# A change to a kernel

A Trainium2 kernel in Tile. Each change is traced through the code before it is run; then its result is given, and at the end why.

## The inputs

From the reference program:

~~~python
kernel_name = 'mk_metaformer_d4_conv_nhwc128_228c95'
~~~

The reference program's inputs, by name, type and shape:

~~~text
x: float32 [4, 64, 128, 128]
L0_conv_k_spec: float32 [1, 8, 16, 9, 2]
L0_conv_k_sw: float32 [1, 8]
L0_conv_k_sb: float32 [8]
L0_conv_q_spec: float32 [1, 8, 16, 9, 2]
L0_conv_q_sw: float32 [1, 8]
L0_conv_q_sb: float32 [8]
L0_conv_v_spec: float32 [1, 8, 16, 9, 2]
L0_conv_v_sw: float32 [1, 8]
L0_conv_v_sb: float32 [8]
L0_conv_p_spec: float32 [8, 1, 32, 17, 2]
L0_conv_p_sw: float32 [8, 1]
L0_conv_p_sb: float32 [1]
L0_conv_m1_spec: float32 [1, 1, 32, 17, 2]
L0_conv_m1_sw: float32 [1, 1]
L0_conv_m1_sb: float32 [1]
L0_conv_m2_spec: float32 [1, 1, 32, 17, 2]
L0_conv_m2_sw: float32 [1, 1]
L0_conv_m2_sb: float32 [1]
L0_conv_n1_g: float32 [1]
L0_conv_n1_b: float32 [1]
L0_conv_an_g: float32 [1]
L0_conv_an_b: float32 [1]
L0_conv_n2_g: float32 [1]
L0_conv_n2_b: float32 [1]
L0_conv_mo_g: float32 [1]
L0_conv_mo_b: float32 [1]
L0_ffn_W: float32 [128, 128]
L0_ffn_V: float32 [128, 128]
L0_ffn_gamma: float32 [128]
L0_ffn_beta: float32 [128]
L1_conv_enc_w: float32 [256, 128]
L1_conv_enc_b: float32 [256]
L1_conv_dec_w: float32 [128, 256]
L1_conv_dec_b: float32 [128]
L1_ffn_router_w: float32 [128, 8]
L1_ffn_router_b: float32 [8]
L1_ffn_expert_w: float32 [8, 128, 128]
L1_ffn_expert_b: float32 [8, 128]
L2_conv_ln_g: float32 [64]
L2_conv_ln_b: float32 [64]
L2_conv_in_proj_w: float32 [256, 64]
L2_conv_conv_w: float32 [128, 1, 4]
L2_conv_conv_b: float32 [128]
L2_conv_x_proj_w: float32 [36, 128]
L2_conv_dt_proj_w: float32 [128, 4]
L2_conv_dt_proj_b: float32 [128]
L2_conv_A_log: float32 [128, 16]
L2_conv_D: float32 [128]
L2_conv_out_proj_w: float32 [64, 128]
L2_conv_fc1_w: float32 [512, 128]
L2_conv_fc1_b: float32 [512]
L2_conv_fc2_w: float32 [128, 512]
L2_conv_fc2_b: float32 [128]
L2_ffn_W: float32 [128, 128]
L2_ffn_V: float32 [128, 128]
L2_ffn_gamma: float32 [128]
L2_ffn_beta: float32 [128]
L3_conv_gcn_weight: float32 [1024, 1024]
L3_conv_gcn_bias: float32 [1024]
L3_conv_gcn_q_w: float32 [256, 1024]
L3_conv_gcn_q_b: float32 [256]
L3_conv_gcn_k_w: float32 [256, 1024]
L3_conv_gcn_k_b: float32 [256]
L3_conv_gcn_v_w: float32 [1024, 1024]
L3_conv_gcn_v_b: float32 [1024]
L3_conv_q_w: float32 [256, 1024]
L3_conv_q_b: float32 [256]
L3_conv_k_w: float32 [256, 1024]
L3_conv_k_b: float32 [256]
L3_conv_v_w: float32 [1024, 1024]
L3_conv_v_b: float32 [1024]
L3_ffn_gate_w: float32 [64, 128]
L3_ffn_gate_b: float32 [64]
L3_ffn_weight1: float32 [64, 129, 512]
L3_ffn_weight2: float32 [64, 513, 128]
~~~

## The kernel

This version passes the check below. Parts that the changes do not touch are left out, as marked.

~~~python
import math
from contextlib import ExitStack
import numpy as np
import concourse.bass as bass
import concourse.tile as tile
from concourse import mybir
from concourse.masks import make_identity
F32 = mybir.dt.float32
I32 = mybir.dt.int32
U32 = mybir.dt.uint32
I8, I16 = mybir.dt.int8, mybir.dt.int16
U8 = mybir.dt.uint8
# ... lines 13 to 18 left out
P = 128
B, H, W, C = 4, 64, 128, 128
NI = B * H
KR = 49
KH = 64 + KR
class Env:
    def __init__(self, ctx, tc):
        self.tc, self.nc = tc, tc.nc
        nc = self.nc
        pool = ctx.enter_context(tc.tile_pool(name="env", bufs=1))
        self.cells = pool
        self.scratch = ctx.enter_context(tc.tile_pool(name="scratch", bufs=4))
        self.ident = pool.tile([P, P], F32, name="ident")
# ... lines 32 to 38 left out
class Plan:
    ENGINES = {"pe": "PE", "act": "Activation", "dve": "DVE", "pool": "Pool"}
    def __init__(self, bufs, turns=""):
        self.bufs, self.steps, self.users, self.last = bufs, [], [], {}
        self.turns = {n: [] for n in turns.split()}
    def block(self, keep=""):
        self.last = {n: self.last[n] for n in keep.split()}
    def step(self, engine, us, reads, writes, fn, new="", late=0.0):
# ... lines 47 to 70 left out
    def emit(self):
# ... lines 72 to 98 left out
        while left:
# ... lines 100 to 112 left out
            for h in holds:
                name = self.users[h][0]
                held = live.setdefault(name, [])
                if len(held) >= self.bufs.get(name, 1 << 30):
                    held.remove(min(
                        (g for g in held if all(end[u] is not None for u in self.users[g][1])),
                        key=lambda g: max(end[u] for u in self.users[g][1]),
# ... lines 120 to 237 left out
def l0_conv(env, x, out, tscr, prm, cst):
    nc, tc = env.nc, env.tc
    KCH = ((0, 11), (11, 22), (22, 32))
    with ExitStack() as ctx:
# ... lines 242 to 258 left out
        with ExitStack() as mctx:
# ... lines 260 to 346 left out
            with tc.tile_pool(name="l0w", bufs=1) as wp:
# ... lines 348 to 363 left out
                    one = wp.tile([1, 2, 144], F32, name="one")
# ... lines 365 to 393 left out
                er, ei, pr, pi = em8[:, 0], em8[:, 1], p[:, :, 0], p[:, :, 1]
# ... lines 395 to 415 left out
            def attention(g, c32, ghigh, acol):
# ... lines 417 to 494 left out
                for (k0, k1), o in zip(KCH, po):
                    u = o[:, 0 : k1 - k0, :]
                    nc.vector.tensor_copy(om[:, 0, k0:k1, 0:17], u[:, :, 0:17])
                    nc.scalar.copy(om[:, 0, k0:k1, 32:49], u[:, :, 17:34])
                    nc.vector.tensor_copy(om[:, 1, k0:k1, 0:17], u[:, :, 17:34])
                    nc.scalar.mul(om[:, 1, k0:k1, 32:49], u[:, :, 0:17], -1.0)
# ... lines 501 to 504 left out
                for r in range(2):
                    for k0 in range(0, 32, 4):
                        pt = psum.tile([KR, 4, P], F32, name="p1")
                        for j in range(4):
                            nc.tensor.transpose(pt[:, j, :], om[:, r, k0 + j, :], env.ident)
                        lc = bp.tile([KR, 4, P], F32, name="lc")
                        (nc.scalar.copy if (k0 // 4) % 2 else nc.vector.tensor_copy)(lc, pt)
                        nc.gpsimd.dma_start(modes[g][:, 32 * r + k0 : 32 * r + k0 + 4, :], lc)
                pt = psum.tile([P, P], F32, name="p1")
                nc.tensor.transpose(pt, ah, env.ident)
                nc.vector.scalar_tensor_tensor(mix[g], pt, acol, env.ident, ALU.mult, ALU.add)
# ... lines 516 to 553 left out
def l0_mixer(env, x, out, tscr, mix, modes, fx, k, sc):
    nc, tc = env.nc, env.tc
    NB, HB, DEEP = 16, 8, 3
    V, S, T = nc.vector, nc.scalar, nc.tensor
    with tc.tile_pool(name="l0y", bufs=1) as yp, tc.tile_pool(name="l0m", bufs=DEEP) as sb, tc.tile_pool(name="l0s", bufs=DEEP) as sm, tc.tile_pool(
        name="l0mp", bufs=2, space=PSUM
    ) as psum, tc.tile_pool(name="l0mq", bufs=1, space=PSUM) as ps1:
# ... lines 561 to 583 left out
        def image_stats(v, src, at, tag, par):
# ... lines 585 to 597 left out
            def dev():
                v["d"] = d = sm.tile([P, NB, 2], F32, name="d")
                V.tensor_sub(d, v["st"][:, :, :, 1], ps.unsqueeze(2).to_broadcast([P, NB, 2]))
                V.tensor_mul(d, d, d)
                V.scalar_tensor_tensor(d, v["st"][:, :, :, 2], 1.0 / 64, d, ALU.mult, ALU.add)
            def mu():
                v["mu"] = small("mu")
                S.copy(v["mu"], ps)
# ... lines 606 to 613 left out
        def spectral(v, src, tag, n, at, par):
# ... lines 615 to 622 left out
            def keep(j):
                def f():
                    S.copy(v["yl"][:, j : j + 4, :], v["p1", j][:, :, 0:64])
# ... lines 626 to 639 left out
            def weigh():
                t = v["p2"]
                v["m"] = sb.tile([KH, 4, HB, 32], F32, name="m", bufs=1)
                wr = k[n + "_w0"].unsqueeze(1).to_broadcast([KH, 2 * HB, 32])
                wi = k[n + "_w1"].unsqueeze(1).to_broadcast([KH, HB, 32])
# ... lines 645 to 657 left out
            def total():
                V.tensor_mul(v["sq"], v["sq"], k["gw"].unsqueeze(1).to_broadcast([KH, HB, 32]))
# ... lines 660 to 669 left out
        def inverse(v, name, modes_of, put, put_us, reads, use, use_us, uses, writes, new=""):
            def quarter(t0):
# ... lines 672 to 692 left out
                for h in range(2):
                    step("dve", use_us, "pb " + uses, writes(t0), lambda h=h: use(h * HB + t0, w["pb"][h]),
# ... lines 695 to 708 left out
        def tokens(g):
# ... lines 710 to 716 left out
            def quarter(c0):
# ... lines 718 to 722 left out
                def keep():
                    eng = S.copy if (c0 // 4) % 2 else V.tensor_copy
# ... lines 725 to 730 left out
        def block(g, y, made, s0, par):
# ... lines 732 to 743 left out
            inverse(
                v, "lo", lambda q, t: v["lo"][q : q + KR, :, t],
                lambda q, t0, gt, pa: S.copy(gt[q : q + 64], pa[q : q + 64]), 1.2, "",
# ... lines 747 to 836 left out
        for g in range(2):
            for n, s0 in enumerate(range(0, P, NB)):
                block(g, *made[g], s0, (8 * g + n) % DEEP)
                if g == n == 0:
                    made.append(tokens(1))
        E = mybir.EngineType
        with tc.manual_schedule(engines={E.PE, E.Activation, E.DVE, E.Pool}):
            plan.emit()
RNN_L, RNN_K, RNN_TOL = 64, 16, 1e-6
def l1_constants():
    return {"l1c_rowend": np.asarray(ROW0[1:] + [1 << 20], np.float32),
            "l1c_diag": np.ascontiguousarray(np.diag(np.arange(1, W + 1)).reshape(W * W), np.int32)}
def rnn_inputs(env, x, xn, gram):
    nc, tc = env.nc, env.tc
    V, S, T, G = nc.vector, nc.scalar, nc.tensor, nc.gpsimd
    NB, DEEP = 16, 2
    with tc.tile_pool(name="rs", bufs=DEEP) as sb, tc.tile_pool(name="rp", bufs=3, space=PSUM) as psum:
# ... lines 854 to 856 left out
        def block(b, l0):
# ... lines 858 to 903 left out
            def turn(j0, w):
                def f():
                    w["pt"] = psum.tile([P, 4, P], F32, name="pt")
                    for j in range(4):
                        T.matmul(w["pt"][:, j, :], v["xl"][:, j0 + j, 0:C], env.ident, start=True, stop=True)
# ... lines 909 to 920 left out
            for j0 in range(0, NB, 4):
# ... lines 922 to 932 left out
                step("act", 0.6, "pt", "", lambda j0=j0, w=w: S.copy(xn[:, l0 + j0 : l0 + j0 + 4, b, :], w["pt"]))
# ... lines 934 to 937 left out
        with tc.manual_schedule(engines={En.PE, En.Activation, En.DVE, En.Pool}):
            plan.emit()
def rnn_ffn(env, x, out, w, vt, gamma, beta):
    nc, tc = env.nc, env.tc
    L, NCH = RNN_L, H * W // RNN_L
    xv, ov = (t.rearrange("(b h) w c -> b (h w) c", b=B).rearrange("b (k l) c -> b k l c", l=L) for t in (x, out))
    with tc.tile_pool(name="rc", bufs=1) as cp:
# ... lines 945 to 958 left out
        with tc.tile_pool(name="rg", bufs=1, space=PSUM) as gp, tc.tile_pool(name="ru", bufs=1) as up:
            pw = gp.tile([P, P], F32, name="pw")
            nc.tensor.transpose(pw, w_sb, env.ident)
            nc.scalar.copy(wt, pw)
# ... lines 963 to 971 left out
            nc.tensor.transpose(pm, mo[:, C : C + 1], env.ident)
# ... lines 973 to 976 left out
            nc.tensor.matmul(pc, env.ident, mo[:, 0:C], start=True, stop=False)
# ... lines 978 to 985 left out
            ones = up.tile([P, 1], F32, name="ones")
            nc.vector.memset(ones, 1.0)
            nc.tensor.matmul(mv[:, 1:2], wq, ones, start=True, stop=True)
# ... lines 989 to 998 left out
            nc.tensor.transpose(pw, w_sb, env.ident)
            nc.scalar.copy(wt, pw)
# ... lines 1001 to 1004 left out
        ) as zp, tc.tile_pool(name="rt", bufs=3, space=PSUM) as tp:
# ... lines 1006 to 1023 left out
            def recurrence():
                xt, state = None, start
                def give(t, done):
                    pt = tp.tile([P, B, C], F32, name="pt")
                    for b in range(B):
                        nc.tensor.matmul(pt[:, b, :], done[:, b, :], env.ident, start=True, stop=True)
# ... lines 1030 to 1045 left out
            with tc.manual_schedule(engines={En.PE, En.Activation, En.DVE}):
# ... lines 1047 to 1054 left out
            nc.tensor.transpose(pm, m, env.ident)
# ... lines 1056 to 1066 left out
def pair_chunks(t, half, flip):
    n = t.shape[1]
    v = t.rearrange("p (a s b) -> p a s b", s=2, b=half)
# ... lines 1070 to 1072 left out
    if half >= SORT_CH:
        for a in range(n // (2 * half)):
            for b in range(0, half, SORT_CH):
                out.append((lo[:, a : a + 1, b : b + SORT_CH], hi[:, a : a + 1, b : b + SORT_CH]))
    else:
        m = SORT_CH // half
        for a in range(0, n // (2 * half), m):
            out.append((lo[:, a : a + m, :], hi[:, a : a + m, :]))
# ... lines 1081 to 1090 left out
def l1_sort(env, dscr, pk, ties):
# ... lines 1092 to 1094 left out
    with tc.tile_pool(name="sk", bufs=1) as kp, tc.tile_pool(name="st", bufs=3) as sb:
        for g in range(2):
            key = kp.tile([P, n], F32, name="key")
            idx = kp.tile([P, n], I16, name="idx")
            for q in range(0, n, n // 4):
                nc.sync.dma_start(key[:, q : q + n // 4], dscr[g * P : g * P + P, q : q + n // 4])
            nc.vector.memset(key[:, 0 :: W + 1], 0.0)
# ... lines 1102 to 1105 left out
            for half, flip in sort_network(n):
                for (a, b), (ia, ib) in zip(pair_chunks(key, half, flip), pair_chunks(idx, half, flip)):
# ... lines 1108 to 1114 left out
                    nc.scalar.copy(ti, ia)
# ... lines 1116 to 1118 left out
                    nc.scalar.copy(a, lo)
# ... lines 1120 to 1123 left out
            ki = key.bitcast(I32)
# ... lines 1125 to 1131 left out
            for half, flip in sort_network(n):
                for a, b in pair_chunks(key, half, flip):
# ... lines 1134 to 1136 left out
                    nc.scalar.copy(a, lo)
# ... lines 1138 to 1143 left out
NSORT = 8192
ROW0 = [n * (2 * W - 1 - n) // 2 for n in range(W)]
SEG, TIES = 256, 64
# ... lines 1147 to 1159 left out
    w = w.rearrange("q a (u s b) -> q a u s b", s=2, b=k)
    return w[:, :, :, 0, :], w[:, :, :, 1, :]
def merge_halves(p, k):
    a, u = NSORT // (2 * p), max(p // k - 1, 1)
    full = slice(None)
    if a > 1:
        return (slice(0, a // 2), full, full), (slice(a // 2, a), full, full)
# ... lines 1167 to 1178 stand in the diff
    stages = list(merge_network(NSORT))
    counts = [NSORT // (2 * p) * (p - k if k < p else p) for p, k in stages]
    starts = [sum(counts[:i]) for i in range(len(stages))]
    with ExitStack() as ctx:
        kp = ctx.enter_context(tc.tile_pool(name="sk", bufs=1))
        mp = ctx.enter_context(tc.tile_pool(name="sm", bufs=3))
        sb = ctx.enter_context(tc.tile_pool(name="sb", bufs=2))
# ... lines 1186 to 1195 left out
        one = kp.tile([P, TIES], F32, name="one")
# ... lines 1197 to 1200 left out
        for g in range(2):
            nc.gpsimd.iota(ranks[g], [[2, NSORT]], base=0, channel_multiplier=0)
            nc.vector.memset(keys[g][:, NPAIR:NSORT], PAD)
# ... lines 1204 to 1207 left out
        def sort_stage(g, i):
            p, k = stages[i]
            lo, hi = merge_pairs(keys[g], p, k)
# ... lines 1211 to 1213 left out
            for part in merge_halves(p, k):
                part = (slice(None),) + part
# ... lines 1216 to 1220 left out
                parts.append((part, c, d))
                nc.scalar.copy(c, l)
# ... lines 1223 to 1229 left out
        def back_stage(g, i):
# ... lines 1231 to 1237 left out
            for part in merge_halves(p, k):
                part = (slice(None),) + part
                l, h, t = lo[part], hi[part], mv[part]
                keep = sb.tile([P, NSORT // 4], I16, name="keep")
                n = l.shape[1] * l.shape[2] * l.shape[3]
                kv = keep[:, 0:n].rearrange("q (a u b) -> q a u b", u=l.shape[2], b=l.shape[3])
                nc.scalar.copy(kv, l)
                nc.vector.copy_predicated(l, t, h)
                nc.vector.copy_predicated(h, t, kv)
        def number(g, v, spare):
            eq = spare.bitcast(I16)[:, 0 : NPAIR - 1]
            nc.vector.tensor_tensor(eq, v[:, 0 : NPAIR - 1], v[:, 1:NPAIR], ALU.is_equal)
# ... lines 1250 to 1255 left out
        def finish(g, ta, tb):
            r = ranks[g]
            rf = ta
            nc.scalar.copy(rf, r)
            cand = sb.tile([P, NSORT // SEG, 8], F32, name="cand")
            at = sb.tile([P, NSORT // SEG, 8], U32, name="at")
# ... lines 1262 to 1270 left out
            for n in range(W - 1):
                nc.sync.dma_start(
                    pv[:, n * W + n + 1 : (n + 1) * W], pi[:, ROW0[n] : ROW0[n] + W - 1 - n]
# ... lines 1274 to 1298 left out
            nc.vector.tensor_tensor(
                cmp, f.unsqueeze(2).to_broadcast([P, TIES, W]), rowend.unsqueeze(1).to_broadcast([P, TIES, W]),
                ALU.is_ge,
            )
            row = sb.tile([P, TIES], F32, name="row")
            nc.vector.tensor_reduce(row, cmp, AX.X, ALU.add)
            col = sb.tile([P, TIES], F32, name="col")
            nc.vector.tensor_scalar(col, row, -0.5, W - 0.5, ALU.mult, ALU.add)
            nc.vector.tensor_mul(col, col, row)
            nc.vector.tensor_sub(col, f, col)
            nc.vector.tensor_add(col, col, row)
            nc.vector.tensor_scalar(col, col, 1.0, None, ALU.add)
            pos = sb.tile([P, 2, TIES], F32, name="pos")
            nc.vector.scalar_tensor_tensor(pos[:, 0, :], row, float(W), col, ALU.mult, ALU.add)
            nc.vector.scalar_tensor_tensor(pos[:, 1, :], col, float(W), row, ALU.mult, ALU.add)
            run = sb.tile([P, TIES], F32, name="run")
# ... lines 1315 to 1321 left out
            nc.vector.tensor_tensor(
                before, pf.unsqueeze(1).to_broadcast([P, n2, n2]), pf.unsqueeze(2).to_broadcast([P, n2, n2]), ALU.is_lt
# ... lines 1324 to 1328 left out
            nc.vector.tensor_mul(rk, rk, tied.unsqueeze(1).to_broadcast([P, 2, TIES]))
            for k, pair in enumerate(((col, row), (row, col), (rk[:, 0], rk[:, 1]))):
# ... lines 1331 to 1333 left out
                pt = psum.tile([P, P], F32, name="pt")
                nc.tensor.transpose(pt, both.rearrange("q s i -> q (s i)"), env.ident)
                nc.scalar.copy(ties[:, k, g * P : g * P + P], pt)
        ns = len(stages)
        E = mybir.EngineType
        with tc.tile_pool(name="low", bufs=2, space=PSUM) as lows, tc.tile_pool(
            name="diff", bufs=4
        ) as diffs, tc.manual_schedule(engines={E.Activation, E.DVE, E.Pool}):
# ... lines 1342 to 1345 left out
        for g in range(2):
            number(g, keys[g], spare)
        with tc.manual_schedule(engines={E.Activation, E.DVE}):
# ... lines 1349 to 1351 left out
        psum = ctx.enter_context(tc.tile_pool(name="sp", bufs=1, space=PSUM))
        finish(0, keys[0], spare)
        finish(1, keys[1], spare)
# ... lines 1355 to 1357 left out
        nc.tensor.transpose(pm, m, env.ident)
# ... lines 1359 to 1363 left out
def l1_distances(env, x, dscr, keys):
    nc, tc = env.nc, env.tc
    V, S, T, G = nc.vector, nc.scalar, nc.tensor, nc.gpsimd
    NB, DEEP = 16, 2
    with tc.tile_pool(name="dc", bufs=1) as cp, tc.tile_pool(name="ds", bufs=DEEP) as sb, tc.tile_pool(
        name="dp", bufs=2, space=PSUM
    ) as psum:
        half = cp.tile([P, P], F32, name="half")
        V.memset(half, -0.5)
        dv = dscr.rearrange("t (n m) -> n t m", n=W)
# ... lines 1374 to 1376 left out
        def block(i):
# ... lines 1378 to 1427 left out
            def diagonal(j0, w):
                def f():
                    w["dg"] = sb.tile([P, 4, P], F32, name="dg", bufs=3)
                    G.tensor_mul(
                        w["dg"], v["q"][:, j0 : j0 + 4].unsqueeze(2).to_broadcast([P, 4, P]),
                        env.ident.unsqueeze(1).to_broadcast([P, 4, P]),
                    )
                return f
            def turn(j0, w):
                def f():
                    w["pt"] = psum.tile([P, 4, P], F32, name="pt")
                    for j in range(4):
                        T.matmul(w["pt"][:, j, :], v["xl"][:, j0 + j, :], env.ident, start=True, stop=True)
                return f
            def keep(j0, w):
                def f():
                    if j0 == 0:
                        v["xT"] = sb.tile([P, NB, P], F32, name="xT")
                    S.copy(v["xT"][:, j0 : j0 + 4, :], w["pt"])
                return f
            def product(j0, w):
                def f():
                    w["pg"] = psum.tile([P, 4, P], F32, name="pg", bufs=3)
                    T.matmul(w["pg"], half, w["dg"], start=True, stop=False)
# ... lines 1452 to 1455 left out
            def add(j0, w):
                def f():
                    if j0 == 0:
                        v["o"] = sb.tile([P, NB, P], F32, name="o")
                    V.scalar_tensor_tensor(
                        v["o"][:, j0 : j0 + 4, :], w["pg"], -2.0,
                        v["q"][:, j0 : j0 + 4].unsqueeze(2).to_broadcast([P, 4, P]), ALU.mult, ALU.add,
                    )
# ... lines 1464 to 1474 stand in the diff
            step("dve", 1.2, "st", "mv d ve", merge, new="mv d ve")
            step("act", 0.5, "ve", "rs", guess, new="rs")
            step("dve", 0.75, "mv ve rs", "rs nb t", refine, new="nb t")
            for j0 in range(0, NB, 4):
                w = {}
                first = j0 == 0
# ... lines 1481 to 1488 left out
                step("pool", 1.3, "q", "dg", diagonal(j0, w), new="dg")
                step("pe", 1.9, "xT xT%d dg" % j0, "pg", product(j0, w), new="pg")
                step("dve", 0.72, "pg q", "o%d" % j0 + " o" * first, add(j0, w), new="o" if first else "")
            step("pool", 1.0, "o o0 o4 o8 o12", "", store, late=4.0)
        for i in range(0, NI, NB):
            block(i)
# ... lines 1495 to 1501 stand in the diff
        ties = tp.tile([P, 3, NI], F32, name="ties")
        with tc.tile_pool(name="keys", bufs=1) as kp:
            keys = [kp.tile([P, NSORT], F32, name="key%d" % i) for i in range(2)]
            l1_distances(env, x, dscr, keys)
            mi = l1_ranks(env, dscr, keys, pk, masks, ties, tables)
        flag = nc.values_load(
            mi[0:1, 0:1], min_val=0, max_val=1, skip_runtime_bounds_check_because="it is a comparison"
        )
        with tc.If(flag > 0):
            l1_sort(env, dscr, pk, ties)
        l1_blocks(env, x, out, pk, ties, cv, ff)
def l1_blocks(env, x, out, pk, ties, cv, ff):
    nc, tc = env.nc, env.tc
    NB, E = 8, 8
    with tc.tile_pool(name="ec", bufs=1) as cp, tc.tile_pool(name="es", bufs=3) as sb, tc.tile_pool(
        name="ep", bufs=1, space=PSUM
    ) as ps1, tc.tile_pool(name="ep2", bufs=2, space=PSUM) as ps2:
# ... lines 1519 to 1532 left out
        nc.vector.tensor_copy(ebb, eb.unsqueeze(2).to_broadcast([P, 2, P]))
# ... lines 1534 to 1552 left out
        nc.vector.tensor_copy(identb, env.ident)
        ones3 = cp.tile([P, 3, E], F32, name="ones3")
        nc.vector.tensor_copy(ones3, env.ident[:, 0:E].unsqueeze(1).to_broadcast([P, 3, E]))
        pp = ps1.tile([3 * E, P], F32, name="pl")
        nc.tensor.matmul(pp, ones3.rearrange("p k e -> p (k e)"), env.ident, start=True, stop=True)
        pick = cp.tile([3 * E, E, P], BF16, name="pick")
        nc.vector.tensor_copy(pick, pp[:, 0:E].unsqueeze(2).to_broadcast([3 * E, E, P]))
# ... lines 1560 to 1564 left out
        V, S, T, G = nc.vector, nc.scalar, nc.tensor, nc.gpsimd
# ... lines 1566 to 1568 left out
        plan = Plan(dict(
            gate=DEEP, rt=2, above=2, below=2, xl=2, wT=2, v=2, gt=1, xg=2, gb=2, gf=2, gr=2, ws=2, ta=2, tb=2,
            pt=2, pv=1, po=1, pl=1, pr=2, pe=1, **{n: DEEP for n in deep},
        ), "ta tb wT v gate rt above below xg gb gf gt " + " ".join(deep))
        step = plan.step
        def normed(v, k, tags, eps, name):
# ... lines 1575 to 1622 left out
            def turn(j0, w):
                def f():
                    w["pt"] = ps2.tile([P, 4, P], F32, name="pt")
                    for j in range(4):
                        T.matmul(w["pt"][:, j, :], v["xl"][:, j0 + j, :], env.ident, start=True, stop=True)
                return f
            for j0 in range(0, NB, 4):
# ... lines 1630 to 1636 left out
                step("act", 0.6, "pt " + name, "%s_%d" % (name, j0),
                     lambda j0=j0, w=w: S.copy(v[name][:, j0 : j0 + 4, :], w["pt"]))
        def attention(v, j0):
            w = {}
            def tied():
                w["ta"] = sb.tile([P, 4, P], BF16, name="ta", bufs=2)
                w["tb"] = sb.tile([P, 4, P], BF16, name="tb", bufs=2)
                for j in range(4):
                    col, row, lack = (ties[:, k, v["i"] + j0 + j : v["i"] + j0 + j + 1] for k in range(3))
                    V.tensor_scalar(w["ta"][:, j, :], placeb, col, None, ALU.is_equal)
                    V.tensor_scalar(w["tb"][:, j, :], placeb, row, lack, ALU.is_equal, ALU.mult)
            def ranks():
                w["pt"] = ps2.tile([P, 4, P], F32, name="pt")
                for j in range(4):
                    T.matmul(w["pt"][:, j, :], env.ident, v["below"][:, j0 + j, :], start=True, stop=False)
                    T.matmul(w["pt"][:, j, :], v["above"][:, j0 + j, :], env.ident, start=False, stop=False)
# ... lines 1653 to 1656 left out
            def values():
# ... lines 1658 to 1660 left out
            def keep():
                w["v"] = sb.tile([P, 4, C + 1], F32, name="v", bufs=2)
                G.memset(w["v"][:, :, C : C + 1], 1.0)
                V.tensor_add(w["v"][:, :, 0:C], w["pv"], cst.unsqueeze(1).to_broadcast([P, 4, C]))
# ... lines 1665 to 1683 left out
            step("pe", 1.0, "xT_%d" % j0, "pv v", values, new="pv v")
# ... lines 1685 to 1688 left out
        def gates(v):
# ... lines 1690 to 1695 left out
            def logits(j0, w):
                def f():
                    if j0 == 0:
                        v["e"] = sb.tile([P, NB, E], F32, name="e")
                    V.tensor_add(
                        v["e"][:, j0 : j0 + 4, :], w["pl"][:, :, 0:E], rb.unsqueeze(1).to_broadcast([P, 4, E])
# ... lines 1702 to 1707 left out
            def shift():
                v["mx"], e = sb.tile([P, NB], F32, name="mx"), v["e"]
                V.tensor_reduce(v["mx"], e, AX.X, ALU.max)
                V.tensor_sub(e, e, v["mx"].unsqueeze(2).to_broadcast([P, NB, E]))
            def share(e, name):
# ... lines 1713 to 1715 left out
                V.tensor_mul(e, e, s.unsqueeze(2).to_broadcast([P, NB, E]))
            def rank():
                ei = v["e"].unsqueeze(3).to_broadcast([P, NB, E, E])
                ej = v["e"].unsqueeze(2).to_broadcast([P, NB, E, E])
                v["gt"] = gt = sb.tile([P, 2, NB, E, E], F32, name="gt", bufs=1)
                V.tensor_tensor(gt[:, 0], ej, ei, ALU.is_gt)
                V.tensor_tensor(gt[:, 1], ej, ei, ALU.is_equal)
                V.tensor_mul(gt[:, 1], gt[:, 1], below.unsqueeze(1).to_broadcast([P, NB, E, E]))
# ... lines 1724 to 1743 left out
        def experts(v, j0):
# ... lines 1745 to 1752 left out
            def keep():
                w["gb"] = sb.tile([3 * E, 4, P], BF16, name="gb", bufs=2)
                S.copy(w["gb"], w["pg"])
            def keep_too():
                w["gf"] = sb.tile([3 * E, 4, P], F32, name="gf", bufs=2)
                S.copy(w["gf"], w["pg"])
# ... lines 1759 to 1761 left out
            def spread(q):
                def f():
                    w["pr", q] = ps2.tile([P, 4, P], F32, name="pr")
                    T.matmul(w["pr", q], pick[:, q, :], w["gb"], start=True, stop=True)
                return f
            def copy(q):
                def f():
                    w["gr", q] = sb.tile([P, 4, P], F32, name="gr", bufs=2)
                    S.copy(w["gr", q], w["pr", q])
                return f
# ... lines 1772 to 1774 left out
            for q in range(E):
                name = "xg%d_%d" % (j0, q)
                step("pe", 0.3, "gb", "pr", spread(q), new="pr")
                if q in (1, 4, 6):
                    step("act", 0.6, "pr", "gr", copy(q), new="gr")
                    step("pool", 1.3, x2 + "gr", name, times(G, q, "gr"))
                else:
                    step("dve", 0.7, x2 + "pr", name, times(V, q, "pr"))
# ... lines 1783 to 1797 left out
        def block(i):
# ... lines 1799 to 1806 left out
            def cast(name, s):
                def f():
                    v[name] = sb.tile([P, NB, W], F32, name=name, bufs=2)
                    half = v["rt"].rearrange("p t m -> p (t m)").bitcast(I16)
                    G.tensor_copy(v[name], half.rearrange("p (t m s) -> p t m s", t=NB, s=2)[:, :, :, s])
# ... lines 1812 to 1828 left out
        with tc.manual_schedule(engines={En.PE, En.Activation, En.DVE, En.Pool}):
            plan.emit()
def l2_conv(env, x, out, prm):
    nc, tc = env.nc, env.tc
    D, S, R, F = 128, 16, 4, 4
    NW, N = 4, 2 * S
    L = NW * C
# ... lines 1836 to 1838 left out
    T = 2 * S
    with ExitStack() as ctx:
        cp = ctx.enter_context(tc.tile_pool(name="mc", bufs=1))
        sb = ctx.enter_context(tc.tile_pool(name="ms", bufs=2))
# ... lines 1843 to 1850 left out
        half = cp.tile([P, P], F32, name="half")
        nc.vector.memset(half, 0.0)
        for b in range(2):
            nc.vector.memset(half[b * H : b * H + H, b * H : b * H + H], 1.0 / H)
# ... lines 1855 to 1857 left out
        for b in range(2):
            s = slice(b * H, b * H + H)
# ... lines 1860 to 1871 left out
        nc.vector.tensor_copy(cwb, cw.unsqueeze(2).to_broadcast([P, 4, P]))
        wconv = cp.tile([P, 4, D], F32, name="wconv")
        for k in range(4):
            pc = pa.tile([P, D], F32, name="pa")
            nc.tensor.matmul(pc, cwb[:, k, :], env.ident, start=True, stop=True)
# ... lines 1877 to 1888 left out
        for k in range(3):
            q = slice(k * N, k * N + N)
            nc.vector.tensor_copy(pick[q], env.ident[q, k * N : k * N + S].unsqueeze(2).to_broadcast([N, S, P]))
# ... lines 1892 to 1912 left out
        def tile_of(box, key, shape, name=None, bufs=2, dt=F32, pool=None):
            box[key] = (pool or sb).tile(shape, dt, name=name or key, bufs=bufs)
            return box[key]
        def norm(n, t0):
# ... lines 1917 to 1946 left out
            def mean():
                nc.tensor.matmul(tile_of(x_, "pm", [P, L], "pn", 1, pool=p1), half, x_["xn"][:, 3:], start=True, stop=True)
# ... lines 1949 to 1952 left out
            def mean2():
                nc.tensor.matmul(tile_of(x_, "pm", [P, L], "pn", 1, pool=p1), half, x_["sq"], start=True, stop=True)
# ... lines 1955 to 1986 left out
        def project(n, t0):
# ... lines 1988 to 1996 left out
            def conv(b, taps):
                hs = slice(b * H, b * H + H)
# ... lines 1999 to 2010 left out
            def gate_in(b):
                hs = slice(b * H, b * H + H)
# ... lines 2013 to 2025 left out
            def bcr_out(b):
                ps = x_["ps%d" % b]
                nc.scalar.copy(tile_of(x_, "bt%d" % b, [3 * N, L], dt=BF16), ps[0 : 3 * N])
                nc.scalar.copy(tile_of(x_, "r%d" % b, [R, L], bufs=1), ps[3 * N :])
                nc.scalar.copy(tile_of(x_, "bc%d" % b, [N, L], bufs=1), ps[0:N])
# ... lines 2031 to 2037 left out
            def middle(b):
                nc.scalar.copy(x_["bt%d" % b][0 : 2 * N], x_["rest%d" % b])
# ... lines 2040 to 2095 left out
        def leave(n, t0):
            g, w0 = chunks[n]
            x_ = boxes[n]
            def sums(b):
                y = tile_of(x_, "y%d" % b, [P, L], bufs=1)
                nc.vector.scalar_tensor_tensor(y, x_["xs%d" % b], dd, x_["py%d" % b], ALU.mult, ALU.add)
# ... lines 2102 to 2107 left out
            def projected(b):
                nc.scalar.copy(tile_of(x_, "o%d" % b, [P, NW * H], bufs=1), x_["po"].rearrange("c w h -> c (w h)"))
            def bias(b):
                res = x_["res%d" % b]
                nc.gpsimd.tensor_tensor(res, res, b2.unsqueeze(1).to_broadcast([P, NW // 2, C]), ALU.add)
            def layer1(b, k0):
                pf = tile_of(x_, "pf", [P, 2, NW * H], "pa", pool=pa)
                x_["pf%d%d" % (b, k0)] = pf
                for k in range(2):
                    nc.tensor.matmul(pf[:, k, :], f1[:, k0 + k, :], x_["o%d" % b], start=True, stop=True)
            def hidden(b, k0):
                if k0 == 0:
                    tile_of(x_, "gl%d" % b, [P, F, NW * H], bufs=1)
                for k in range(k0, k0 + 2):
                    nc.scalar.activation(
                        x_["gl%d" % b][:, k, :], x_["pf%d%d" % (b, k0)][:, k - k0, :], AF.Identity, bias=b1[:, k : k + 1]
# ... lines 2124 to 2169 left out
        def decay(t):
            x_, b, s, _ = unit(t)
            da = sb.tile([P, L], F32, name="da", bufs=5)
            nc.scalar.activation(da, x_["dt%d" % b], AF.Exp, scale=am[:, s : s + 1])
            live["da", t] = da
# ... lines 2175 to 2190 left out
        def one_state(t):
# ... lines 2192 to 2196 left out
            nc.vector.tensor_tensor_scan(
                h, live.pop(("da", t)), live.pop(("db", t)), 0.0 if first else state[b][:, s : s + 1],
# ... lines 2199 to 2205 left out
        def summed(t):
            x_, b, s, _ = unit(t)
            if s == 0:
                tile_of(x_, "py%d" % b, [P, L], "py", 1, pool=p1)
            nc.tensor.matmul(x_["py%d" % b], env.ident, live.pop(("gs", t)), start=(s == 0), stop=(s == S - 1))
        nc.scalar.activation(minus1, minus1, AF.Copy)
        E_ = mybir.EngineType
        with tc.manual_schedule(engines={E_.PE, E_.Activation, E_.DVE, E_.Pool}):
# ... lines 2214 to 2242 left out
def norm_steps(env, plan, sb, v, n, eps, src, table=False):
    V, S = env.nc.vector, env.nc.scalar
# ... lines 2245 to 2281 left out
def l3_nodes(env, x, xl, poolT):
    nc, tc = env.nc, env.tc
    V, S, T, G = nc.vector, nc.scalar, nc.tensor, nc.gpsimd
    NB, DEEP = 16, 3
    with tc.tile_pool(name="ns", bufs=DEEP) as sb, tc.tile_pool(name="np", bufs=2, space=PSUM) as psum:
# ... lines 2287 to 2289 left out
        def block(g, w0):
# ... lines 2291 to 2312 left out
            def turn():
                v["pt"] = psum.tile([P, P], F32, name="pt")
                T.matmul(v["pt"], v["p"], env.ident, start=True, stop=True)
# ... lines 2316 to 2323 left out
            for j in range(0, NB, 4):
                step("act", 1.5, "rs nb", "xa%d" % j, scale(S, j, j + 1, j + 2))
                parts.append("xa%d" % j)
                e = (V, "dve", 0.35) if j < 8 else (G, "pool", 0.5)
                step(e[1], e[2], "rs nb", "xb%d" % j, scale(e[0], j + 3))
                parts.append("xb%d" % j)
# ... lines 2330 to 2336 left out
        with tc.manual_schedule(engines={En.PE, En.Activation, En.DVE, En.Pool}):
            plan.emit()
def l3_graph(env, x, xl, gb, prm):
    nc, tc = env.nc, env.tc
    PIX, G, KT, O = 1024, 32, 8, 2
    TOP = 2 * G // 3
    with ExitStack() as mctx:
# ... lines 2344 to 2346 left out
        mp = mctx.enter_context(tc.tile_pool(name="gm", bufs=1))
        sb = mctx.enter_context(tc.tile_pool(name="gs", bufs=3))
        psum = mctx.enter_context(tc.tile_pool(name="gp", bufs=2, space=PSUM))
# ... lines 2350 to 2373 left out
        row = mp.tile([P, PIX], F32, name="row")
# ... lines 2375 to 2380 left out
        for b in range(B):
            s = slice(b * G, b * G + G)
# ... lines 2383 to 2388 left out
        ai = adj.unsqueeze(2).to_broadcast([P, G, G])
        aj = adj.unsqueeze(1).to_broadcast([P, G, G])
        gt = row.rearrange("p (i j) -> p i j", i=G)
        nc.vector.tensor_tensor(gt, aj, ai, ALU.is_equal)
# ... lines 2393 to 2395 left out
        keep = mp.tile([P, G], F32, name="keep")
# ... lines 2397 to 2408 left out
        for b in range(B):
            s = slice(b * G, b * G + G)
            nc.vector.tensor_copy(blk[s, s], adj[s])
        pa = psum.tile([P, P], F32, name="pa")
        nc.tensor.transpose(pa, blk, env.ident)
        adjT = mp.tile([P, P], F32, name="adjT")
        nc.scalar.copy(adjT, pa)
# ... lines 2416 to 2426 left out
        def wide(src, wname):
            for h in range(0, PIX, O * P):
# ... lines 2429 to 2434 left out
                nc.scalar.copy(row[:, h : h + O * P], ps)
# ... lines 2436 to 2438 left out
        for k in range(KT):
            ps = psum.tile([P, P], F32, name="pa")
            nc.tensor.matmul(ps, row[:, k * P : k * P + P], adjT, start=True, stop=True)
            nc.scalar.activation(posT[:, k, :], ps, AF.Identity, bias=bias[:, k : k + 1])
        query = project("q", posT, P)
        key = project("k", poolT, 2 * P)
# ... lines 2445 to 2447 left out
        nc.vector.tensor_add(row, row, vb)
        tz = mp.tile([P, 16, 2, H], F32, name="tz")
        nc.vector.memset(tz, 0.0)
        for g in range(2):
            pa = psum.tile([P, P], F32, name="pa")
            for o in range(O):
                nc.tensor.matmul(
                    pa, key[:, o, g * P : g * P + P], query[:, o, :], start=(o == 0), stop=(o == O - 1)
                )
            att = mp.tile([P, G], F32, name="adj")
            for b in range(2):
                s = slice(b * H, b * H + H)
# ... lines 2460 to 2462 left out
            for b in range(2):
                s = slice(b * H, b * H + H)
                nc.vector.tensor_copy(blk[s, (2 * g + b) * G : (2 * g + b + 1) * G], att[s])
            pa = psum.tile([P, P], F32, name="pa")
            nc.tensor.transpose(pa, blk, env.ident)
            attT = mp.tile([P, P], F32, name="adjT")
            nc.scalar.copy(attT, pa)
            for h in range(2):
                ps = psum.tile([P, 512], F32, name="pw")
                nc.tensor.matmul(ps, attT, row[:, h * 512 : h * 512 + 512], start=True, stop=True)
                for b in range(2):
                    s = slice(b * H, b * H + H)
# ... lines 2475 to 2482 left out
def l3_layer(env, x, out, cv, ff):
    nc, tc = env.nc, env.tc
    V, S, T, G = nc.vector, nc.scalar, nc.tensor, nc.gpsimd
    E, K, N, KH, NB = 64, 8, H * W, 4, 16
    rows = out.rearrange("t w c -> (t w) c")
    with ExitStack() as ctx:
# ... lines 2489 to 2492 left out
        lp = ctx.enter_context(tc.tile_pool(name="xl", bufs=1))
        lg = [lp.tile([P, N], F32, name="lg0"), xl[0][:, 0 : W // 2, :].rearrange("p w c -> p (w c)")]
        xg = [xl[0][:, 64 + K * g : 64 + K * g + K, :] for g in range(2)]
        dg = xl[0][:, 80 : 80 + K + 1, :]
        ring = [xl[0][:, w : w + 16, :] for w in (96, 112)] + [xl[1][:, w : w + 16, :] for w in range(0, W, 16)]
# ... lines 2498 to 2507 left out
        ones = lp.tile([P, P], F32, name="ones")
        V.memset(ones, 1.0)
        first_row = [lp.tile([P, 1], F32, name="row%d" % g) for g in range(2)]
# ... lines 2511 to 2513 left out
        at = [lp.tile([P, K], F32, name="at%d" % g) for g in range(2)]
        ai = [lp.tile([P, K], I32, name="ai%d" % g) for g in range(2)]
        pr = [lp.tile([P, K], F32, name="pr%d" % g) for g in range(2)]
        DEEP = 3
        with tc.tile_pool(name="go", bufs=DEEP) as sb, tc.tile_pool(name="gp", bufs=2, space=PSUM) as psum:
# ... lines 2519 to 2521 left out
            def block(g, w0):
# ... lines 2523 to 2550 left out
                def turn(w):
                    def f():
                        w["pt"] = psum.tile([P, 4, P], F32, name="pt")
                        for j in range(4):
                            T.matmul(w["pt"][:, j, :], w["xq"][:, j, :], env.ident, start=True, stop=True)
                    return f
                def keep(w):
                    def f():
                        w["xT"] = sb.tile([P, 4, P], F32, name="xT")
                        S.copy(w["xT"], w["pt"])
# ... lines 2561 to 2569 left out
                def logits(j, w):
                    def f():
                        for b in range(2):
                            s = slice(b * E, b * E + E)
# ... lines 2574 to 2596 left out
            def choose(g):
# ... lines 2598 to 2600 left out
                def largest():
                    v["top"] = lp.tile([P, K], F32, name="top%d" % g)
                    V.max(v["top"], lg[g])
                def places():
                    idx = lp.tile([P, K], U32, name="idx%d" % g)
# ... lines 2606 to 2612 left out
                def fetch():
                    for k in range(K):
                        G.indirect_dma_start(
                            out=xg[g][:, k, :], out_offset=None, in_=rows,
                            in_offset=bass.IndirectOffsetOnAxis(ap=ai[g][:, k : k + 1], axis=0),
                        )
                def exps():
                    v["sum"] = lp.tile([P, 1], F32, name="sum%d" % g)
                    S.activation(pr[g], v["top"], AF.Exp, bias=v["nm"])
                    S.activation(lg[g], lg[g], AF.Exp, bias=v["nm"], accum_out=v["sum"])
                def shares():
                    V.reciprocal(v["sum"], v["sum"])
                    V.tensor_scalar(pr[g], pr[g], v["sum"], None, ALU.mult)
# ... lines 2626 to 2630 left out
                def factors():
                    v["f"] = lp.tile([P, K + 1], F32, name="f%d" % g)
                    n = lp.tile([P, K], F32, name="n%d" % g)
                    V.tensor_mul(v["f"][:, 0:K], pr[g], v["rs"])
                    V.tensor_mul(n, pr[g], v["nb"])
                    V.tensor_reduce(v["f"][:, K : K + 1], n, AX.X, ALU.add)
                def diagonals():
                    G.tensor_mul(
                        dg, v["f"].unsqueeze(2).to_broadcast([P, K + 1, P]),
                        env.ident.unsqueeze(1).to_broadcast([P, K + 1, P]),
                    )
                def mean():
                    v["pt"] = psum.tile([P, 2, 8, 8], F32, name="pt")
                    pt = v["pt"].rearrange("p b j e -> p (b j e)")
                    for k in range(K):
                        T.matmul(pt, xg[g][:, k, :], dg[:, k, :], start=(k == 0), stop=False)
                    T.matmul(pt, ones, dg[:, K, :], start=False, stop=True)
                def spread():
                    for b in range(2):
                        S.copy(own_z[:, :, :, 2 * g + b], v["pt"][:, b])
# ... lines 2651 to 2653 left out
                step("act", 7.5, "nm top at", lgn + " pr sum", exps)
                step("dve", 0.5, "sum", "pr", shares)
                step("pool", 5.0, lgn, "zp", clear)
                told = plan.last
                def tokens():
                    plan.last = told | {"out": plan.last["out"]}
                    step("pool", 9.0, "at out", "x", fetch, late=3.0)
                    first, rest = norm_steps(env, plan, sb, v, K, env.eps5, "x")
                    for j in range(0, K, 4):
                        first(j, "x")
                    rest()
                    step("dve", 0.7, "pr rs nb", "f", factors)
# ... lines 2666 to 2670 left out
            for g in range(2):
                for w0 in range(0, W, NB):
                    block(g, w0)
                later.append(choose(g))
            for tell in later:
                tell()
            En = mybir.EngineType
            with tc.manual_schedule(engines={En.PE, En.Activation, En.DVE, En.Pool}):
                plan.emit()
# ... lines 2680 to 2685 stand in the diff
                count[0] += 1
                src = src.rearrange("(h j e) d o -> h e j d o", h=2, j=4)[h, e]
                if kind == 1:
                    nc.sync.dma_start(t, src[:, 0:C, :].rearrange("j d h -> d j h"))
                    return t
                nc.sync.dma_start(t, src[:, 0 : KH * P, :].rearrange("j (h k) o -> h j (k o)", k=KH))
                return t.rearrange("p j (k o) -> p j k o", k=KH)
            b1 = [ep.tile([P, KH * P], F32, name="b1%d" % h) for h in range(2)]
            b2 = [ep.tile([P, C], F32, name="b2%d" % h) for h in range(2)]
            for h in range(2):
                es = slice(h * 32, h * 32 + 32)
# ... lines 2697 to 2699 left out
            oT = ep.tile([P, B, E], F32, name="oT")
            for h in range(2):
# ... lines 2702 to 2706 left out
                            ph[32 * j : 32 * j + 32], zp[:, 4 * h + j, 32 * e : 32 * e + 32], w1[:, j, :],
                            start=(e == 0), stop=(e == 7),
                        )
                hd = sb.tile([P, P, KH], F32, name="hd")
                V.tensor_add(hd.rearrange("p h k -> p (h k)"), ph, b1[h])
                S.activation(hd, hd, AF.Gelu)
                pt = psum.tile([P, KH, P], F32, name="pt")
# ... lines 2714 to 2719 stand in the diff
                    for k in range(KH):
                        for j in range(4):
                            T.matmul(
                                po[32 * j : 32 * j + 32], hz[h][:, 4 * k + j, 32 * e : 32 * e + 32], w2[:, j, k, :],
                                start=(e == 0 and k == 0), stop=(e == 7 and k == KH - 1),
                            )
                ob = sb.tile([P, C], F32, name="ob")
                V.tensor_add(ob, po, b2[h])
# ... lines 2728 to 2749 stand in the diff
                og = sb.tile([P, C], F32, name="og")
                S.copy(og, pt)
                for k0 in range(0, K, 4):
                    py = psum.tile([P, 4, C], F32, name="py")
                    for k in range(4):
# ... lines 2755 to 2764 stand in the diff
        nc = tc.nc
        dp = ctx.enter_context(tc.tile_pool(name="dram", bufs=1, space=DRAM))
        state = [dp.tile([NI, W, C], F32, name="state%d" % i) for i in range(5)]
        tokens = dp.tile([NI, W, C], F32, name="tokens")
        dist = dp.tile([NI, W * W], F32, name="dist")
        pk = [dp.tile([P * W * W, 1], I32, name="pk%d" % g) for g in range(2)]
# ... lines 2771 to 2806 left out
    out = nc.dram_tensor("out_0", (B, H, W, C), F32, kind="ExternalOutput").ap()
# ... lines 2808 to 2811 left out
~~~

## The check

Each version is built for the chip and then run in the instruction-level simulator with its race detector on. The run must end, and the outputs must be finite and agree with the reference within bounds. A version can fail by a data race, a semaphore race, a deadlock, NaN or inf, wrong values, a read of memory that it has not written, or a refusal by the build. The simulator fills memory that was never written with NaN and refuses most reads of bytes that still belong to an earlier tile. Tile gives a tile its slot at its first write; tiles of one tag take their slots in the order in which the code first writes them, while other ready work may be reordered; a deadlock over slots is found when the kernel is built. The race detector takes semaphore waits and drains, with what follows from them, as order. Queue order serves between TensorE's matmuls and transposes, except in the row-tile case below; on another engine it does not order a compute instruction's write after an earlier compute instruction's read, whatever the distance. It also counts as data races, when nothing orders them, two engines on one PSUM bank and 32-partition quadrant, reads included; two matmuls from different row tiles of one tiling mode into one bank and quadrant; and two Pool instructions in which different Q7 cores both read or both write the same 16 partitions, the cores being counted from each operand's start partition. A wait on an engine's compute instruction covers its earlier compute instructions. Most reads of SBUF or PSUM bytes last written under another tensor's name are refused, padding included.

## Change 1, to the kernel above

~~~diff
--- before.py
+++ after.py
@@ -1167,12 +1167,10 @@
     if u > 1:
         return (full, slice(0, u // 2), full), (full, slice(u // 2, u), full)
     return (full, full, slice(0, k // 2)), (full, full, slice(k // 2, k))
-def load_pairs(nc, dscr, key, g, rows, half):
-    s = slice(half * P // 2, (half + 1) * P // 2)
+def load_pairs(engines, dscr, key, g, rows):
     for n in rows:
-        nc.sync.dma_start(
-            key[s, ROW0[n] : ROW0[n] + W - 1 - n],
-            dscr[g * P + s.start : g * P + s.stop, n * W + n + 1 : (n + 1) * W],
+        engines[n % len(engines)].dma_start(
+            key[:, ROW0[n] : ROW0[n] + W - 1 - n], dscr[g * P : (g + 1) * P, n * W + n + 1 : (n + 1) * W]
         )
 def l1_ranks(env, dscr, keys, pk, masks, ties, tables):
     nc, tc = env.nc, env.tc
@@ -1464,11 +1462,9 @@
                 return f
             def store():
                 G.dma_start(dv[:, i : i + NB, :], v["o"])
-                j = i // NB - 5
-                if j >= 8:
-                    load_pairs(nc, dscr, keys[1], 1, range(43 * (j - 8), min(43 * (j - 7), W - 1)), 0)
-                elif j >= 0:
-                    load_pairs(nc, dscr, keys[0], 0, range(32 * (j % 4), min(32 * (j % 4) + 32, W - 1)), j // 4)
+                j = i // NB - 9
+                if j >= 0:
+                    load_pairs([nc.sync], dscr, keys[0], 0, range(19 * j, min(19 * (j + 1), W - 1)))
             step("sp", 0.1, "", "xt", load, new="xt", late=4.0)
             for j in range(0, NB, 4):
                 step("dve", 1.15, "xt", "st", stats(j), new="st" if j == 0 else "")
@@ -1495,7 +1491,7 @@
         En = mybir.EngineType
         with tc.manual_schedule(engines={En.PE, En.Activation, En.DVE, En.Pool}):
             plan.emit()
-        load_pairs(nc, dscr, keys[1], 1, range(W - 1), 1)
+        load_pairs([nc.sync, S, G], dscr, keys[1], 1, range(W - 1))
 def l1_layer(env, x, out, dscr, pk, masks, cv, ff, tables):
     nc, tc = env.nc, env.tc
     with tc.tile_pool(name="ties", bufs=1) as tp:
@@ -2680,6 +2676,23 @@
         with tc.tile_pool(name="xe", bufs=1) as ep, tc.tile_pool(name="xf", bufs=2) as sb, tc.tile_pool(
             name="xp", bufs=2, space=PSUM
         ) as psum, tc.tile_pool(name="xq", bufs=1, space=PSUM) as pacc:
+            mt = [ep.tile([P, K, P], F32, name="mt%d" % g) for g in range(2)]
+            def sharers():
+                for g in range(2):
+                    da = sb.tile([P, K, P], F32, name="da", bufs=1)
+                    G.tensor_mul(
+                        da, at[g].unsqueeze(2).to_broadcast([P, K, P]), env.ident.unsqueeze(1).to_broadcast([P, K, P])
+                    )
+                    all_at = sb.tile([P, K, P], F32, name="all_at", bufs=1)
+                    for k in range(0, K, 4):
+                        pt = psum.tile([P, 4, P], F32, name="pt")
+                        T.matmul(pt, ones, da[:, k : k + 4, :], start=True, stop=True)
+                        S.copy(all_at[:, k : k + 4, :], pt)
+                    for k in range(K):
+                        m = sb.tile([P, K, P], F32, name="m") if k else mt[g]
+                        V.tensor_scalar(m, all_at, at[g][:, k : k + 1], pr[g][:, k : k + 1], ALU.is_equal, ALU.mult)
+                        if k:
+                            V.tensor_add(mt[g], mt[g], m)
             count = [0]
             def weights(src, h, e, kind):
                 t = ring[count[0] % len(ring)].rearrange("p (j a) c -> p j (a c)", j=4)
@@ -2714,6 +2727,8 @@
                 for k in range(KH):
                     T.transpose(pt[:, k, :], hd[:, :, k], env.ident)
                 V.tensor_copy(own(hz[h]), pt.rearrange("p k (j e b) -> p (k j) e b", j=4, e=8))
+                if h == 0:
+                    sharers()
                 po = pacc.tile([P, C], F32, name="po%d" % h)
                 for e in range(8):
                     w2 = weights(ff["weight2"], h, e, 2)
@@ -2728,22 +2743,6 @@
                 pt = psum.tile([P, 32, B], F32, name="pt")
                 T.transpose(pt.rearrange("p e b -> p (e b)"), ob, env.ident)
                 S.copy(oT[:, :, 32 * h : 32 * h + 32], pt.rearrange("p e b -> p b e"))
-            mt = [ep.tile([P, K, P], F32, name="mt%d" % g) for g in range(2)]
-            for g in range(2):
-                da = sb.tile([P, K, P], F32, name="da", bufs=1)
-                G.tensor_mul(
-                    da, at[g].unsqueeze(2).to_broadcast([P, K, P]), env.ident.unsqueeze(1).to_broadcast([P, K, P])
-                )
-                all_at = sb.tile([P, K, P], F32, name="all_at", bufs=1)
-                for k in range(0, K, 4):
-                    pt = psum.tile([P, 4, P], F32, name="pt")
-                    T.matmul(pt, ones, da[:, k : k + 4, :], start=True, stop=True)
-                    S.copy(all_at[:, k : k + 4, :], pt)
-                for k in range(K):
-                    m = sb.tile([P, K, P], F32, name="m") if k else mt[g]
-                    V.tensor_scalar(m, all_at, at[g][:, k : k + 1], pr[g][:, k : k + 1], ALU.is_equal, ALU.mult)
-                    if k:
-                        V.tensor_add(mt[g], mt[g], m)
             for g in range(2):
                 pt = psum.tile([P, C], F32, name="pt")
                 T.transpose(pt, oT[:, 2 * g : 2 * g + 2, :].rearrange("p b e -> p (b e)"), env.ident)
@@ -2755,10 +2754,12 @@
                         T.matmul(py[:, k, :], mt[g][:, k0 + k, :], og, start=True, stop=True)
                     V.tensor_add(xg[g][:, k0 : k0 + 4, :], xg[g][:, k0 : k0 + 4, :], py)
                     for k in range(k0, k0 + 4):
-                        G.indirect_dma_start(
+                        write = G.indirect_dma_start(
                             out=rows, out_offset=bass.IndirectOffsetOnAxis(ap=ai[g][:, k : k + 1], axis=0),
                             in_=xg[g][:, k, :], in_offset=None,
                         )
+                        tc.add_to_no_dep_group("chosen", write.ins)
+                        tc.declare_no_dep(write.ins, group="chosen", reason="a row written twice gets the same values")
 def metaformer(tc, a, out, cst):
     with ExitStack() as ctx:
         env = Env(ctx, tc)
~~~

### Trace

1. The diff, hunk by hunk.
 - `load_pairs` loses `half` and the 64-partition slice `s`. It takes a list of engines and moves 128 partitions per DMA.
 - `store` in `l1_distances` starts its loads at block 9 instead of 5, 19 rows a time, into `keys[0]` only, on `nc.sync`.
 - The tail load now covers all of `keys[1]`, split over `nc.sync`, `S` and `G`.
 - In `l3_layer` the `mt` tiles and the sharing computation become `sharers()`, called in the `h == 0` pass after `hz[h]` is filled. It touches tags `da`, `all_at`, `m`, `mt0`, `mt1` and the PSUM tag `pt`.
 - The old copy of that block is removed.
 - The 16 scatters into `rows` are put in a no-dependency group "chosen".

2. Coverage of `keys[0]`. Blocks run `for i in range(0, NI, NB)`, with NI = 256 and NB = 16, so i // NB is 0 to 15. `j = i // NB - 9` gives j = 0 to 6 for blocks 9 to 15. j = 0 loads rows 0 to 18, j = 3 loads 57 to 75, and j = 6 loads `range(114, min(133, 127))`, which is 114 to 126. Together that is 0 to 126, all 127 rows with no gap. For n = 0 the destination is columns 0:127 and the source 1:128. For n = 126, ROW0[126] = 126·129/2 = 8127, so the destination is 8127:8128 and the source is 126·128+127 = 16255 to 16256. Both are one element wide.

3. Is the source written by then? `dv[:, i : i + NB, :]` stores rows t = i..i+15 of `dscr`. `keys[0]` reads t = 0..127, which blocks 0 to 7 write. The first load is traced after the store of block 9, provided stores are emitted in block order, as the old code also needed, with less slack: block 5 read t = 0..63 from blocks 0 to 3. The new distance is two blocks against two before. The store and the load are ordinary traced DMAs on a DRAM tile, so the sync DMA gets a wait on the store. The emission order lies in left-out lines of `emit`, but all stores are steps of the single Pool engine with equal costs.

4. `keys[1]` reads t = 128..255, from blocks 8 to 15. The call stands after `plan.emit()`, so every store precedes it in trace order. n % 3 sends n = 0 to sync, 1 to scalar, 2 to gpsimd and 126 to sync. `S` and `G` are bound in `l1_distances` by `V, S, T, G = ...`. The trip from half 0 to full width also removes the former j >= 8 loads of `keys[1]`, so no row is loaded twice and none is missed.

5. Legality of those DMAs. Source and destination are both F32, so no cast is needed and HWDGE from SP or ACT is allowed. The destination takes its partitions from dim 0. Descriptors per DMA are at most 128 runs a side over 16 engines, far below the 65,535 per engine of the SP and Activation queues. Destinations are disjoint columns, with `ROW0[n+1] = ROW0[n] + 127 - n`. The readers in `l1_ranks` (`number`, the merge stages) and the memset of NPAIR:NSORT either touch other columns or are traced later, with waits on each DMA. These hunks leave no unordered pair.

6. `sharers()`: are its operands ready? It reads `at[g]`, `pr[g]`, `env.ident` and `ones`. `at`, `pr` and `ones` are in `lp`, and `pr` gets its last write in `shares` within the earlier `plan.emit()`. The printed lines between the new and old places (transposes, `po` matmuls, `ob`, `oT`) do not write them. `lg[1]`, `dg` and `ring` are views of `xl`, whereas `da`, `all_at`, `m` and `mt` are own tiles, so the weight DMAs into `ring` cannot hit them.

7. Slots and space for `sharers()`. The tags, shapes and pools are the same as before, so SBUF and PSUM totals stay. PSUM `pt` has two slots: the `[P, KH, P]` tile is 4·128·4 = 2048 bytes, one bank, and the `[P, 4, P]` tiles are as large. The sequence is hd transposes into `pt`, evacuated by `V.tensor_copy`, then four `pt` (g = 0, 1; k = 0, 4) each evacuated by `S.copy`, then the final `pt`. Each release depends only on instructions written earlier. `da` with bufs=1 for g = 1 waits for the two matmuls of g = 0, and `all_at` likewise waits for the eight `tensor_scalar`. `m` goes through two slots over 7 uses for each g. No cycle arises.

8. Could the inserted matmuls disturb an accumulation? `ph` has ended with `stop=(e == 7)`, and `po` for h = 0 is first written after the call. Live tiles never share a bank. The closure runs once, only when h is 0, and fills both `mt[0]` and `mt[1]`, which are read later in the `py` matmuls. A `tensor_scalar` with two [P, 1] F32 scalars has matching dtypes.

9. The scatters. Each `G.indirect_dma_start` writes 128 rows of 512 bytes in `rows`, at `ai[g][:, k : k + 1]`, with k = 0..7 and g = 0, 1. Previously the write-after-write on `rows` made each wait for the last one. `tc.declare_no_dep(write.ins, group="chosen", ...)` asks to drop exactly those waits. Can two of them name one row? 64 experts per batch each pick their 8 best of 8192 tokens, and experts may pick the same token. The `is_equal` sum in `mt` exists for that case, and the reason string says "a row written twice". So a row can occur at k = 0 of one partition and k = 3 of another.

10. Does anything else order two scatters? Before k = 0..3 comes `V.tensor_add(xg[g][:, k0 : k0 + 4, :], ...)`, so the Pool queue waits on Vector once per four. That is a wait for input data and not for an earlier scatter's completion. k = 0 and k = 1 follow each other on the Pool queue with nothing between. The Trainium skill (DMA: Bandwidth & Descriptors) says that two DMAs through one queue are not ordered in their writes and that only the full completion semaphore orders them. Reuse of a completion semaphore could order some distant pairs, not neighbours.

11. Is the value argument sound? For duplicates, `mt[p, k, q]` is the sum over k' of `pr[p, k']` where `at[p, k']` equals the chosen index, in the same order for both slots, and the gathered row is the same. So the bytes agree and the result does not depend on which lands last. The values would be right. The check, however, takes semaphore waits and drains as order, and nothing printed exempts equal-valued writes. Whether the declaration also silences the detector is not shown.

12. Do the scatters lose other order? The gather that fills `xg` precedes the add by data, and a gather is no member of "chosen". The earlier stores of `out` precede the gathers. Those relations stay.

13. Weighing. The load and `sharers()` hunks close. The remaining place is the set of indirect writes to `rows`: overlapping DRAM rows with no completion wait between neighbours. The forecast is a data race between two of these scatters. The doubt is that the declared group may be honoured by the detector as well, in which case the version would pass with right values.

Verdict before the run: it fails with a data race (chance of passing: 45 in 100).

### Result

The version failed with a data race.

~~~text
RaceCondition: Single-core race (core 0)
WRITE(out_0) without proper synchronization with prior op WRITE(out_0) that updates DMASW4_49 to 960, but this WRITE only waited on DMASW4_49 >= 944. Both are SDMA packets (numbered per (queue, engine) ring, over the whole run, in the order their producers registered them): prior is packet #332 on SWDGE queue 0 (qPoolDynamic) engine 0; current is packet #333 on SWDGE queue 0 (qPoolDynamic) engine 4: different SDMA engines of one queue, and nothing but a waited semaphore orders packets across engines. Remedy: wait the earlier DMA's semaphore before issuing the later one, or keep every packet of [cut]
Prior Instruction I-95496 :  PL DMACopy wait:S[DVE_49]>=24896 out=[dt.float32@out_0_set:[[128, 32768], [1, 128]]] in=[dt.float32@xl0_91446_set+8192:[[16384, 128], [1, 128]], dt.int32@ai0_92995_set:[[8, 128], [1, 1]], R[Pool_last_index_95494]] queue=qPoolDynamic mode=Copy oob_is_err=True cce_op=AluOpType.bypass single_packet=False ant_dge_precooked=False  update:S[DMASW4_49]+=16
Current Instruction I-95499 :  PL DMACopy out=[dt.float32@out_0_set:[[128, 32768], [1, 128]]] in=[dt.float32@xl0_91446_set+8320:[[16384, 128], [1, 128]], dt.int32@ai0_92995_set+1:[[8, 128], [1, 1]], R[Pool_last_index_95497]] queue=qPoolDynamic mode=Copy oob_is_err=True cce_op=AluOpType.bypass single_packet=False ant_dge_precooked=False  update:S[DMASW5_49]+=16
~~~

## Trying a fix

Steps 9 and 10 found this fault. I-95496 and I-95499 are the neighbouring scatters k = 0 and k = 1 of `ai0`; the second waits only for DMASW4_49 >= 944, not 960. The repair must restore the completion wait that group "chosen" removed; equal values supply no order.

~~~diff
--- before.py
+++ after.py
@@ -2755,10 +2755,8 @@
                     V.tensor_add(xg[g][:, k0 : k0 + 4, :], xg[g][:, k0 : k0 + 4, :], py)
                     for k in range(k0, k0 + 4):
-                        write = G.indirect_dma_start(
+                        G.indirect_dma_start(
                             out=rows, out_offset=bass.IndirectOffsetOnAxis(ap=ai[g][:, k : k + 1], axis=0),
                             in_=xg[g][:, k, :], in_offset=None,
                         )
-                        tc.add_to_no_dep_group("chosen", write.ins)
-                        tc.declare_no_dep(write.ins, group="chosen", reason="a row written twice gets the same values")
 def metaformer(tc, a, out, cst):
     with ExitStack() as ctx:
~~~

Without the group, every scatter conflicts with the previous one on `rows`, so Tile restores the write-after-write wait, as in the kernel that passed. No tile, slot or byte of space is added. The new loads and `sharers()` run before the reported scatter, so a fault there would probably have shown first. What remains is a small chance of a later fault among the final scatters or in the value comparison. Chance of passing: 94 in 100.

The patched version passed the check.

The run confirms that the waits between the scatters close the race; the patched version was not run on a chip. The patch cures the fault but adds more order than needed: it also gives up the independence of scatters of different g, whose rows likely lie in different batches (the index arithmetic is left out). The load and `sharers()` hunks stay; no run tested either alone.

## Why change 1 failed

Where no drain stands between the two DMAs, only a waited semaphore orders packets across DMA engines: the message states this rule, and the Trainium skill (DMA: Bandwidth & Descriptors) says the same. Before the change, Tile's write-after-write dependency on `rows` supplied that wait for each scatter.

On a chip the harm is unlikely (not run). By the code both writers of a row carry the same bytes: the same gathered row plus the same sum through `mt`. Either landing order leaves the same data, so only the checker objects.

The trace in hindsight. The forecast was right, and by the true cause. Steps 9 and 10 decided it.

In step 3 "less slack" is false: by its own count the distance is two blocks in both versions (block 5 after block 3, block 9 after block 7). Nothing in the forecast rests on it. Recounted and correct: rows 0 to 126, ROW0[126] = 8127, source 16255 to 16256, 2048 bytes per `pt`, 16 scatters.

Step 3 rested partly on the left-out lines of `emit`. Step 12's claim about the gathers rested on a reading of the declaration.

The doubt of step 11, whether the declaration also silences the detector, is settled: it did not in this run, although by the code the values are equal. The patched version keeps the load and `sharers()` hunks and passes, so neither fails this check there.

To carry over. When a change declares DMA writes independent, check whether two of them can hit the same bytes. Equal values may make the result safe, but this checker still demands a completion wait, so declare independence only for writes whose bytes are disjoint, or which other waits already order.
